# A change to a kernel

A Trainium2 kernel in raw Bass. Each change is traced through the code before it is run; then its result is given, and at the end why.

## The inputs

From the reference program:

~~~python
kernel_name = 'mk_gnn_preln_d1_gnn_r8_fca230'
_drawn_inputs = setup_inputs
def setup_inputs(seed: int=0):
    np.random.seed(seed)
    _w = jnp.asarray
    def _rec_inputs():
        import jax
        import jax.numpy as jnp
        _gk = jax.random.key(seed)
        x = -0.000202 + 1 * jax.random.normal(jax.random.fold_in(_gk, 1), (6250, 64), jnp.float32)
        _s = jax.random.randint(jax.random.fold_in(_gk, 2), (100000,), 0, 6250, jnp.int32)
        _d = jax.random.randint(jax.random.fold_in(_gk, 3), (100000,), 0, 6250, jnp.int32)
        _loop = jnp.arange(6250, dtype=jnp.int32)
        src = jnp.concatenate([_s, _d, _loop])
        dst = jnp.concatenate([_d, _s, _loop])
        _o = jnp.argsort(dst, stable=True)
        src = src[_o]
        dst = dst[_o]
        edge_attr_64 = -5.16925e-05 + 1.00005 * jax.random.normal(jax.random.fold_in(_gk, 11), (206250, 64), jnp.float32)
        return (x, src, dst, edge_attr_64)
    x, src, dst, edge_attr_64 = _rec_inputs()
    def _L0_gnn_setup():
        import jax, jax.numpy as jnp
        import numpy as np
        N_NODES = 12500
        N_EDGES = 200000
        D = 64
        key = jax.random.key(seed)
        ks = jax.random.split(key, 7)
        x = jax.random.normal(ks[0], (N_NODES, D), dtype=jnp.float32)
        edge_index = jax.random.randint(ks[1], (2, N_EDGES), 0, N_NODES, dtype=jnp.int64)
        edge_attr = jax.random.normal(ks[2], (N_EDGES, D), dtype=jnp.float32)
        s = 1.0 / np.sqrt(D)
        W1 = jax.random.normal(ks[3], (D, D), dtype=jnp.float32) * s
        b1 = jnp.zeros((D,), dtype=jnp.float32)
        W2 = jax.random.normal(ks[4], (D, D), dtype=jnp.float32) * s
        b2 = jnp.zeros((D,), dtype=jnp.float32)
        return {'x': x, 'edge_index': edge_index, 'edge_attr': edge_attr, 'W1': W1, 'b1': b1, 'W2': W2, 'b2': b2}
    _L0_gnn_all = _L0_gnn_setup()
    _L0_gnn_in = {k: v for k, v in _L0_gnn_all.items() if k in ('W1', 'b1', 'W2', 'b2')}
    del _L0_gnn_all
    return {'x': x, 'src': src, 'dst': dst, 'edge_attr_64': edge_attr_64, 'L0_gnn_W1': _L0_gnn_in['W1'], 'L0_gnn_b1': _L0_gnn_in['b1'], 'L0_gnn_W2': _L0_gnn_in['W2'], 'L0_gnn_b2': _L0_gnn_in['b2']}
def setup_inputs(seed=0):
    import zlib
    import numpy as np
    out = dict(_drawn_inputs(seed))
    spreads = {'L0_gnn_b1': (0.0, 0.8), 'L0_gnn_b2': (0.0, 0.8)}
    factors = {}
    for name, (base, spread) in spreads.items():
        noise = np.random.default_rng([zlib.crc32(name.encode()), seed]).standard_normal(out[name].shape)
        drawn = base * np.exp(spread * noise) if base else spread * noise
        out[name] = jnp.asarray(drawn.astype(out[name].dtype))
    for name, factor in factors.items():
        out[name] = (out[name] * factor).astype(out[name].dtype)
    return out
~~~

## The kernel

This version passes the check below. Parts that the changes do not touch are left out, as marked.

~~~python
from contextlib import ExitStack
import numpy as np
import concourse.bass as bass
from concourse import mybir
from concourse.alu_op_type import AluOpType as ALU
ACT = mybir.ActivationFunctionType
F32 = mybir.dt.float32
I32 = mybir.dt.int32
AX_X = mybir.AxisListType.X
P = 128
D = 64
EPS = 1e-5
N_NODES = 6250
N_EDGES = 206250
NODES_PER_PART = -(-N_NODES // P)
NODES_PAD = NODES_PER_PART * P
GROUP = 7
N_GROUPS = NODES_PER_PART // GROUP
assert N_GROUPS * GROUP == NODES_PER_PART
TILES_PER_CHUNK = 13
CHUNK = TILES_PER_CHUNK * P
N_CHUNKS = -(-N_EDGES // CHUNK)
EDGES_PAD = N_CHUNKS * CHUNK
SLOTS = 4
TURNS = N_CHUNKS // SLOTS
assert TURNS * SLOTS == N_CHUNKS
STEP = round(P * N_NODES / N_EDGES)
MARGIN = 2 * STEP
SPAN = 5 * STEP
WIN = (TILES_PER_CHUNK - 1) * STEP + SPAN
AGG_COLS = MARGIN + NODES_PAD + WIN
BLOCK = 64
N_BLOCKS = NODES_PAD // BLOCK
BANK = 512
TURN_ROWS = (4, GROUP - 4)
FIRST_HALF = 4
POOL_CENTRES = (1, 3, 5)
STEP_COLS = GROUP * P // 2
EARLY_GROUPS = N_GROUPS - 1
EARLY_NODES = EARLY_GROUPS * GROUP * P
LAST_ROWS = 3
PARTS = [range(g * GROUP, (g + 1) * GROUP) for g in range(EARLY_GROUPS)] + \
    [range(EARLY_GROUPS * GROUP, NODES_PER_PART - LAST_ROWS), range(NODES_PER_PART - LAST_ROWS, NODES_PER_PART)]
PENULT = EARLY_GROUPS
LAST = PENULT + 1
LAST_NODES = PARTS[LAST][0] * P
LAST_CHUNK = -(-LAST_NODES * N_EDGES // (N_NODES * CHUNK)) + 4
STEPS = [(part, start, start + STEP_COLS) for part in range(EARLY_GROUPS) for start in (0, STEP_COLS)] + \
    [(part, 0, len(PARTS[part]) * P) for part in (PENULT, LAST)]
EARLY_CHUNK = -(-EARLY_NODES * N_EDGES // (N_NODES * CHUNK)) + 4
EARLY_TURNS = range(28, TURNS)
assert SLOTS * EARLY_TURNS[0] <= EARLY_CHUNK + 2
PE_TILES = (3, 4, 3, 4)
PE_FIRST = (3, 3, 3, 4)
PE_LAST = ((3, 4, 3, 4), (3, 2, 3, 2), (2, 2, 2, 2))
PE_MAX = max(PE_TILES)
PE_TURN = sum(PE_TILES)
assert PE_FIRST[-1] == PE_TILES[-1] and PE_MAX == max(*PE_FIRST, *PE_LAST[0], *PE_LAST[1], *PE_LAST[2])
CAND = GROUP
KEY_BLOCKS = N_GROUPS
CAND_BANKS = 4
F16 = mybir.dt.float16
BF16 = mybir.dt.bfloat16
SCALE = 2048.0
assert D ** 0.5 * SCALE < 65504
ROUND = 1.5 * 2.0 ** 23
def pe_tiles(t, u):
    if isinstance(t, int):
        return PE_FIRST[u] if t == 0 else PE_LAST[t - EARLY_TURNS[0]][u] if t in EARLY_TURNS else PE_TILES[u]
    return PE_TILES[u]
def pool_tiles(t, u):
    return TILES_PER_CHUNK - pe_tiles(t, u)
def pe_before(t, u, i=0):
    if isinstance(t, int):
        return sum(pe_tiles(c // SLOTS, c % SLOTS) for c in range(t * SLOTS + u)) + i
    return t * PE_TURN + (sum(PE_FIRST) - PE_TURN + sum(PE_TILES[:u]) + i)
def pool_through(t, u):
    if isinstance(t, int):
        return sum(pool_tiles(k, u) for k in range(t + 1))
    return t * pool_tiles(1, u) + pool_tiles(0, u)
def cand_bank(t, u, i):
    if isinstance(t, int) and t == 0:
        return (sum(PE_FIRST[:u]) + i + PE_TURN - sum(PE_FIRST)) % CAND_BANKS
    if isinstance(t, int) and t in EARLY_TURNS:
        return (pe_before(t, u, i) - pe_before(EARLY_TURNS[0], 0)) % CAND_BANKS
    return (sum(PE_TILES[:u]) + i) % CAND_BANKS
def bank_uses_before(t, u, i):
    if isinstance(t, int):
        used = [pe_before(k // SLOTS, k % SLOTS, j) + 1 for k in range(t * SLOTS + u + 1)
                for j in range(pe_tiles(k // SLOTS, k % SLOTS))
                if (k < t * SLOTS + u or j < i) and cand_bank(k // SLOTS, k % SLOTS, j) == cand_bank(t, u, i)]
        return used[-1] if used else None
    place = sum(PE_TILES[:u]) + i
    same = [q for q in range(place) if q % CAND_BANKS == place % CAND_BANKS]
    if same:
        return pe_before(t, 0, same[-1] + 1)
    return pe_before(t, 0, [q for q in range(PE_TURN) if q % CAND_BANKS == place % CAND_BANKS][-1] + 1 - PE_TURN)
EARLY_AT = EARLY_CHUNK + 5
assert EARLY_AT + EARLY_GROUPS < N_CHUNKS and N_CHUNKS - SLOTS < LAST_CHUNK < N_CHUNKS
def early_first(c):
    return c - EARLY_AT if 0 <= c - EARLY_AT < EARLY_GROUPS else None
PENULT_STEP, LAST_STEP = len(STEPS) - 2, len(STEPS) - 1
def steps_through(part):
    return sum(p <= part for p, _, _ in STEPS)
def early_second(c):
    return early_first(c - 1)
def build(nc, x_rows, x_cols, src_t, src_keys, src_cands, dst_t, base_t, edges_t, w1, b1, w2, b2, out):
    h_table = nc.dram_tensor("h_table", [NODES_PAD, D], F32, kind="Internal").ap()
    h_store = h_table.rearrange("(a p b) d -> p a (b d)", a=N_GROUPS, p=P)
    key_table = nc.dram_tensor("key_table", [P, P * PE_MAX], F16, kind="Internal").ap()
    with ExitStack() as ctx:
        def sb(name, shape, dt=F32):
            return ctx.enter_context(nc.sbuf_tensor(name, shape, dt))
        def sem(name):
            return ctx.enter_context(nc.semaphore(name))
# ... lines 116 to 147 left out
        rel_min = sb("rel_min", [P, 1])
        low = sb("low", [P, 1])
        outside = sb("outside", [P, 1])
        outside_i = sb("outside_i", [1, 1], I32)
        idx = [sb(f"idx{u}", [P, TILES_PER_CHUNK], I32) for u in range(SLOTS)]
        edge = [sb(f"edge{u}", [P, TILES_PER_CHUNK, D]) for u in range(SLOTS)]
        gath = [sb(f"gath{u}", [P, TILES_PER_CHUNK, D]) for u in range(SLOTS)]
        msg = [sb(f"msg{u}", [P, TILES_PER_CHUNK, D]) for u in range(SLOTS)]
        onehot = [sb(f"onehot{u}", [P, TILES_PER_CHUNK, WIN]) for u in range(SLOTS)]
        src_k = sb("src_k", [P, P * PE_MAX], I32)
        key_h = sb("key_h", [P, P * PE_MAX], F16)
        src_c = sb("src_c", [P, N_CHUNKS, PE_MAX], I32)
        cand_mask = sb("cand_mask", [P, N_CHUNKS * PE_MAX, CAND])
        key_iota_i = sb("key_iota_i", [P, KEY_BLOCKS], I32)
        key_iota = sb("key_iota", [P, KEY_BLOCKS])
        table_hi = sb("table_hi", [P, KEY_BLOCKS, D, CAND], F16)
        table_lo = sb("table_lo", [P, KEY_BLOCKS, D, CAND], F16)
        key = [sb(f"key{u}", [P, P * PE_MAX], F16) for u in range(SLOTS)]
        keyhot = [sb(f"keyhot{i}", [P, KEY_BLOCKS, P * PE_MAX], F16) for i in range(2)]
        quot_k = [keyhot[0][:, 2 * i:2 * i + 2, :].rearrange("p a e -> p (a e)").bitcast(F32) for i in range(2)]
        scratch = x_sq[:, :, :].rearrange("p j d -> p (j d)")[:, 0:4 * N_CHUNKS * PE_MAX]
        src_cf, quot_c0, quot_c1, cand = [
            scratch[:, i * N_CHUNKS * PE_MAX:(i + 1) * N_CHUNKS * PE_MAX].rearrange("p (c r) -> p c r", r=PE_MAX)
            for i in range(4)]
        picked = [sb(f"picked{i}", [P, D, CAND]) for i in range(PE_MAX)]
        agg = sb("agg", [D, AGG_COLS])
        w1_sb = sb("w1_sb", [D, D])
        w2_sb = sb("w2_sb", [D + 1, D])
        b1_sb = sb("b1_sb", [D, 1])
        stray, stray_lo = [
            done.rearrange("p a b -> p (a b)")[:, 0:N_CHUNKS * TILES_PER_CHUNK]
            .rearrange("p (c r) -> p c r", r=TILES_PER_CHUNK) for done in (out_sb[:, :, :], cand_mask[:, :, :])]
        stray_rel = sb("stray_rel", [P, TILES_PER_CHUNK])
        stray_hot = keyhot[0][:, 0:4, :].rearrange("p a e -> p (a e)")[:, 0:2 * TILES_PER_CHUNK * BLOCK].bitcast(F32) \
            .rearrange("p (r w) -> p r w", w=BLOCK)
        ps = [ctx.enter_context(nc.psum_tensor(f"ps{i}", [P, BANK], F32)) for i in range(4)]
        ps_cand = [ctx.enter_context(nc.psum_tensor(f"ps_cand{i}", [P, BANK], F32)) for i in range(CAND_BANKS)]
# ... lines 185 to 202 left out
        summed_sq = sem("summed_sq")
        std_ready = sem("std_ready")
        h_ready = sem("h_ready")
        h_stored = sem("h_stored")
        turned = sem("turned")
        turned_copied = sem("turned_copied")
        outside_ready = sem("outside_ready")
        outside_counted = sem("outside_counted")
        flag_ready = sem("flag_ready")
        keys_made = sem("keys_made")
        keys_stored = sem("keys_stored")
        table_hi_made = sem("table_hi_made")
        table_made = sem("table_made")
        key_loaded = [sem(f"key_loaded{u}") for u in range(SLOTS)]
        keyhot_ready = sem("keyhot_ready")
        cands_ready = sem("cands_ready")
        masked = sem("masked")
        selected = sem("selected")
        idx_loaded = [sem(f"idx_loaded{u}") for u in range(SLOTS)]
        edge_loaded = [sem(f"edge_loaded{u}") for u in range(SLOTS)]
        gathered = [sem(f"gathered{u}") for u in range(SLOTS)]
        slot_taken = sem("slot_taken")
        summed = sem("summed")
        msg_ready = sem("msg_ready")
        onehot_ready = sem("onehot_ready")
        scattered = sem("scattered")
        accumulated = sem("accumulated")
        g_free = sem("g_free")
        g_idx_loaded = sem("g_idx_loaded")
        g_edge_loaded = sem("g_edge_loaded")
        g_gathered = sem("g_gathered")
# ... lines 234 to 239 left out
        g_accumulated = sem("g_accumulated")
        layer1_done = sem("layer1_done")
        z1_ready = sem("z1_ready")
        layer2_done = sem("layer2_done")
        out_ready = sem("out_ready")
# ... lines 245 to 250 left out
        def gather_rows(u, tiles, signal):
            for r in range(tiles):
                nc.gpsimd.indirect_dma_start(
                    out=gath[u][:, r, :], out_offset=None, in_=h_table,
                    in_offset=bass.IndirectOffsetOnAxis(ap=idx[u][:, r:r + 1], axis=0),
                ).then_inc(signal, 16)
        def window_hots(u):
            flat = onehot[u][:, :, :].rearrange("p r w -> p (r w)")
            def hots(r, whole):
                if whole:
                    return flat[:, r * (WIN - STEP):r * (WIN - STEP) + WIN], slice(0, WIN)
                return onehot[u][:, r, 0:SPAN], slice(r * STEP, r * STEP + SPAN)
            return hots
        def stray_hots(r, whole):
            return stray_hot[:, r, :], slice(0, BLOCK)
        def first(t):
            return isinstance(t, int) and t == 0
        def back(t, u, n):
            return (t, u - n) if u >= n else (t - 1, u - n + SLOTS)
        def iota_grid(n):
            return iota_f[:, 0:n].unsqueeze(1).to_broadcast([P, TILES_PER_CHUNK, n])
        def scatter(u, hots, bank, signal):
            for r in range(TILES_PER_CHUNK):
                hot, cols = hots(r, r in (0, TILES_PER_CHUNK - 1))
                last = nc.tensor.matmul(bank[0:D, cols], msg[u][:, r, :], hot, start=(r == 0),
                                        stop=(r == TILES_PER_CHUNK - 1))
            last.then_inc(signal, 1)
        def message(u):
            return nc.scalar.activation(msg[u][:, :, :], edge_sum, ACT.Relu)
        def centre(engine, g):
            return engine.tensor_tensor(x_a[:, group_rows(g), :], x_a[:, group_rows(g), :],
                                        row_mean[:, group_rows(g)].unsqueeze(2).to_broadcast([P, GROUP, D]),
                                        ALU.subtract)
        def group_rows(g):
            return slice(g * GROUP, (g + 1) * GROUP)
        def first_layer(k, bank, done, last_read):
            part, start, stop = STEPS[k]
            node = MARGIN + PARTS[part][0] * P
            if last_read is not None:
                nc.tensor.wait_ge(*last_read)
            nc.tensor.matmul(bank[0:D, 0:stop - start], w1_sb[:, :], agg[:, node + start:node + stop],
                             start=True, stop=True).then_inc(done, 1)
        def first_relu(k, bank, done, ready):
            part, start, stop = STEPS[k]
            nc.scalar.wait_ge(done, k + 1)
            nc.scalar.activation(z1[0:D, part % 2, start:stop], bank[0:D, 0:stop - start], ACT.Relu,
                                 bias=b1_sb[:, 0:1]).then_inc(ready, 1)
        def second_layer(part, bank, ready, done, last_read):
            nc.tensor.wait_ge(ready, steps_through(part))
            if last_read is not None:
                nc.tensor.wait_ge(*last_read)
            for i in range(len(PARTS[part])):
                last = nc.tensor.matmul(bank[:, i * D:(i + 1) * D], z1[:, part % 2, i * P:(i + 1) * P],
                                        w2_sb[:, :], start=True, stop=True)
            last.then_inc(done, 1)
        def part_rows(part):
            return slice(PARTS[part][0], PARTS[part][-1] + 1)
        def add_residual(part, bank, done, ready):
            nc.vector.wait_ge(done, part + 1)
            nc.vector.tensor_tensor(out_sb[:, part_rows(part), :], x_b[:, part_rows(part), :],
                                    bank[:, 0:len(PARTS[part]) * D].rearrange("p (j d) -> p j d", d=D),
                                    ALU.add).then_inc(ready, 1)
        def store_out(part, ready, stored):
            nc.sync.wait_ge(ready, part + 1)
            nc.sync.dma_start(out[:, part_rows(part), :], out_sb[:, part_rows(part), :]).then_inc(stored, 16)
        block = ctx.enter_context(nc.Block())
        @block.sync
        def _(sp):
# ... lines 319 to 326 left out
            for u in range(SLOTS):
                sp.dma_start(key[u][:, :], key_table[u].partition_broadcast(P)).then_inc(key_loaded[u], 16)
            for g in range(N_GROUPS):
                sp.wait_ge(h_ready, g + 1)
                sp.dma_start(h_store[:, g, :], h_a[:, group_rows(g), :].rearrange("p b d -> p (b d)")
                             ).then_inc(h_stored, 16)
            for u in range(SLOTS):
                sp.dma_start(edge[u][:, :, :], edges_t[u]).then_inc(edge_loaded[u], 16)
            sp.dma_start(b1_sb[:, :], b1).then_inc(weights_loaded, 16)
            sp.dma_start(w1_sb[:, :], w1).then_inc(weights_loaded, 16)
            sp.dma_start(w2_sb[0:D, :], w2).then_inc(weights_loaded, 16)
            sp.dma_start(w2_sb[D:D + 1, :], b2).then_inc(weights_loaded, 16)
            sp.dma_start(x_b[:, :, :], x_cols).then_inc(weights_loaded, 16)
            def load_chunk(t, u):
                row = bass.ds(t * SLOTS + u, 1)
                sp.wait_ge(keyhot_ready, t * SLOTS + (u + 1 - SLOTS))
                sp.dma_start(key[u][:, :], key_table[row].rearrange("c e -> (c e)").partition_broadcast(P)
                             ).then_inc(key_loaded[u], 16)
                sp.wait_ge(gathered[u], 16 * pool_through(t - 1, u) if isinstance(t, int) else
                           t * (16 * pool_tiles(1, u)) + 16 * (pool_tiles(0, u) - pool_tiles(1, u)))
                sp.dma_start(idx[u][:, :], src_t[row].rearrange("c p r -> (c p) r")).then_inc(idx_loaded[u], 16)
                sp.wait_ge(summed, t * SLOTS + (u + 1 - SLOTS))
                sp.dma_start(edge[u][:, :, :], edges_t[row].rearrange("c p r d -> (c p) r d")
                             ).then_inc(edge_loaded[u], 16)
            with sp.Fori(1, EARLY_TURNS[0]) as t:
                for u in range(SLOTS):
                    load_chunk(t, u)
            for t in EARLY_TURNS:
                for u in range(SLOTS):
                    load_chunk(t, u)
            for part in range(LAST):
                store_out(part, out_ready, out_stored)
            sp.wait_ge(flag_ready, 1)
            flag = sp.value_load(outside_i[0:1, 0:1], min_val=0, max_val=P)
            with sp.If(flag > 0):
                with sp.Fori(0, N_CHUNKS) as c:
                    sp.wait_ge(g_free, c + 1)
                    sp.dma_start(idx[0][:, :], src_t[bass.ds(c, 1)].rearrange("c p r -> (c p) r")).then_inc(g_idx_loaded, 16)
                    sp.dma_start(edge[0][:, :, :], edges_t[bass.ds(c, 1)].rearrange("c p r d -> (c p) r d")).then_inc(g_edge_loaded, 16)
                for part in range(LAST):
# ... lines 367 to 371 left out
        def _(pool):
            nc.gpsimd.iota(iota_i[:, :], [[1, P]], base=0, channel_multiplier=0).then_inc(iota_made, 1)
            nc.gpsimd.iota(iota_p[:, :], [[0, 1]], base=0, channel_multiplier=1).then_inc(iota_made, 1)
            nc.gpsimd.iota(key_iota_i[:, :], [[P, KEY_BLOCKS]], base=0, channel_multiplier=1).then_inc(iota_made, 1)
            nc.gpsimd.iota(tile_start[:, :], [[STEP, TILES_PER_CHUNK]], base=-MARGIN,
                           channel_multiplier=0).then_inc(iota_made, 1)
# ... lines 378 to 393 left out
            def gather_chunk(t, u):
                pool.wait_ge(idx_loaded[u], t * 16 + 16)
                pool.wait_ge(summed, t * SLOTS + (u + 1 - SLOTS))
                pool.sem_inc(slot_taken, 1)
                gather_rows(u, pool_tiles(t, u), gathered[u])
# ... lines 399 to 405 left out
            flag = pool.value_load(outside_i[0:1, 0:1], min_val=0, max_val=P)
            with pool.If(flag > 0):
                with pool.Fori(0, N_CHUNKS) as c:
                    pool.wait_ge(g_free, c + 1)
                    pool.wait_ge(g_idx_loaded, c * 16 + 16)
# ... lines 411 to 413 left out
        def _(act):
            for g in range(0, N_GROUPS, 2):
                act.dma_start(x_a[:, group_rows(g), :], x_rows[:, g, :, :]).then_inc(x_loaded[g], 16)
            act.dma_start(src_c[:, :, :], src_cands).then_inc(meta_loaded, 16)
            act.dma_start(dst_i[:, :, :], dst_t).then_inc(meta_loaded, 16)
            act.dma_start(base_i[:, :], base_t.partition_broadcast(P)).then_inc(meta_loaded, 16)
            act.wait_ge(consts_made, 1)
            nc.scalar.activation(root_seen[:, :], eps_col[:, :], ACT.Sqrt)
            for g in range(N_GROUPS):
                if g in POOL_CENTRES:
                    act.wait_ge(centred_by_pool, POOL_CENTRES.index(g) + 1)
                else:
                    act.wait_ge(centred, g + 1 - sum(k < g for k in POOL_CENTRES))
                nc.scalar.activation(x_sq[:, group_rows(g), :], x_a[:, group_rows(g), :], ACT.Square
                                     ).then_inc(squared, 1)
            for groups in (range(FIRST_HALF), range(FIRST_HALF, N_GROUPS)):
                j = slice(groups[0] * GROUP, (groups[-1] + 1) * GROUP)
                act.wait_ge(summed_sq, groups[-1] + 1)
                nc.scalar.activation(row_std[:, j], row_ssq[:, j], ACT.Sqrt, bias=eps_col[:, 0:1],
                                     scale=1.0 / D).then_inc(std_ready, 1)
            agg_rows = agg[0:D, MARGIN:MARGIN + NODES_PAD].rearrange("d (a p b) -> d a b p", a=N_GROUPS, b=GROUP)
            for g in range(N_GROUPS):
                act.wait_ge(h_ready, g + 1)
                nc.scalar.activation(table_hi[:, g, :, :], h_a[:, group_rows(g), :].rearrange("p b d -> p d b"),
                                     ACT.Copy, scale=SCALE).then_inc(table_hi_made, 1)
                for bank, n in enumerate(TURN_ROWS):
                    b = sum(TURN_ROWS[:bank])
                    act.wait_ge(turned, g * len(TURN_ROWS) + bank + 1)
                    nc.scalar.activation(agg_rows[:, g, b:b + n, :],
                                         ps[bank][0:D, 0:n * P].rearrange("d (b p) -> d b p", p=P),
                                         ACT.Copy).then_inc(turned_copied, 1)
            def round_chunk(t, u, between=None):
                act.wait_ge(summed, t * SLOTS + (u + 1))
                message(u).then_inc(msg_ready, 1)
                if between is not None:
                    for k in (2 * between, 2 * between + 1):
                        first_relu(k, ps[2 + k % 2], layer1_done, z1_ready)
            with act.Fori(0, EARLY_TURNS[0]) as t:
                for u in range(SLOTS):
                    round_chunk(t, u)
            act.wait_ge(table_made, N_GROUPS)
            act.wait_ge(masks_made, 1)
            nc.scalar.activation(z1[D:D + 1, :, :].rearrange("p k n -> p (k n)"),
                                 cand_mask[D:D + 1, :, :].rearrange("p t b -> p (t b)")[:, 0:4 * STEP_COLS],
                                 ACT.Copy, scale=0.0, bias=1.0).then_inc(ones_made, 1)
            act.wait_ge(weights_loaded, 16 * 5)
            for t in EARLY_TURNS:
                for u in range(SLOTS):
                    round_chunk(t, u, early_first(t * SLOTS + u + 1))
            first_relu(PENULT_STEP, ps[2], layer1_done, z1_ready)
            act.wait_ge(flag_ready, 1)
            flag = act.value_load(outside_i[0:1, 0:1], min_val=0, max_val=P)
            with act.If(flag > 0):
                with act.Fori(0, N_CHUNKS) as c:
                    act.wait_ge(g_summed, c + 1)
                    message(0).then_inc(g_msg, 1)
                for k in range(LAST_STEP):
                    first_relu(k, ps[k % 2], again_layer1, again_z1)
            first_relu(LAST_STEP, ps[2], layer1_done, z1_ready)
        @block.vector
        def _(dve):
            steps = [0]
            def then(ins):
                steps[0] += 1
                ins.then_inc(dve_step, 1)
                dve.wait_ge(dve_step, steps[0])
            nc.vector.memset(ones_col[:, :], 1.0)
            for u in range(SLOTS):
                nc.vector.memset(onehot[u][:, :, SPAN:], 0.0).then_inc(zeros_made, 1)
            nc.vector.memset(eps_col[:, :], EPS).then_inc(consts_made, 1)
            dve.wait_ge(iota_made, 3)
            nc.vector.tensor_copy(key_iota[:, :], key_iota_i[:, :])
            nc.vector.tensor_copy(iota_pf[:, :], iota_p[:, :])
            then(nc.vector.tensor_copy(iota_f[:, :], iota_i[:, :]))
            nc.vector.tensor_scalar(ident[:, :], iota_f[:, :], iota_pf[:, 0:1], None,
                                    ALU.is_equal).then_inc(ident_made, 1)
            def quotient(out, steps_of, n):
                then(nc.vector.tensor_scalar(steps_of[0], n, 1.0 / CAND, -(CAND // 2) / CAND, ALU.mult, ALU.add))
                then(nc.vector.tensor_scalar(steps_of[1], steps_of[0], ROUND, None, ALU.add))
                return nc.vector.tensor_scalar(out, steps_of[1], -ROUND, None, ALU.add)
            dve.wait_ge(keys_loaded, 16)
            quotient(key_h[:, :], quot_k, src_k[:, :]).then_inc(keys_made, 1)
            def compare_keys(t, u):
                n = pe_tiles(t, u) * P
                dve.wait_ge(key_loaded[u], t * 16 + 16)
                if u >= 2 or not first(t):
                    dve.wait_ge(cands_ready, pe_before(*back(t, u, 1)))
                for a in range(KEY_BLOCKS):
                    last = nc.vector.tensor_scalar(keyhot[u % 2][:, a, 0:n], key[u][:, P * PE_MAX - n:],
                                                   key_iota[:, a:a + 1], 1.0 / SCALE, ALU.is_equal, ALU.mult)
                last.then_inc(keyhot_ready, 1)
            def means(g):
                dve.wait_ge(dve_sums, g + 1)
                nc.vector.tensor_scalar(row_mean[:, group_rows(g)], row_sum[:, group_rows(g)], 1.0 / D, None,
                                        ALU.mult).then_inc(mean_ready, 1)
                if g not in POOL_CENTRES:
                    dve.wait_ge(mean_ready, g + 1)
                    centre(nc.vector, g).then_inc(centred, 1)
            for g in range(N_GROUPS):
                dve.wait_ge(x_loaded[g], 16)
                nc.vector.tensor_reduce(row_sum[:, group_rows(g)], x_a[:, group_rows(g), :], AX_X,
                                        ALU.add).then_inc(dve_sums, 1)
                if g >= 1:
                    means(g - 1)
            means(N_GROUPS - 1)
            for g in range(N_GROUPS):
# ... lines 520 to 522 left out
            for half, groups in enumerate((range(FIRST_HALF), range(FIRST_HALF, N_GROUPS))):
# ... lines 524 to 526 left out
                for g in groups:
                    dve.wait_ge(squared, g + 1)
                    nc.vector.scalar_tensor_tensor(
                        out=h_a[:, group_rows(g), :], in0=x_a[:, group_rows(g), :], scalar=0.0,
                        in1=row_rstd[:, group_rows(g)].unsqueeze(2).to_broadcast([P, GROUP, D]),
                        op0=ALU.max, op1=ALU.mult).then_inc(h_ready, 1)
            compare_keys(0, 0)
            for g in range(N_GROUPS):
                dve.wait_ge(table_hi_made, g + 1)
                nc.vector.scalar_tensor_tensor(out=table_lo[:, g, :, :],
                                               in0=h_a[:, group_rows(g), :].rearrange("p b d -> p d b"), scalar=SCALE,
                                               in1=table_hi[:, g, :, :], op0=ALU.mult, op1=ALU.subtract
                                               ).then_inc(table_made, 1)
            def candidate_masks(chunks):
                tiles = slice(chunks.start * PE_MAX, chunks.stop * PE_MAX)
                n = tiles.stop - tiles.start
                return nc.vector.tensor_tensor(cand_mask[:, tiles, :],
                                               cand[:, chunks, :].rearrange("p c r -> p (c r)").unsqueeze(2)
                                               .to_broadcast([P, n, CAND]),
                                               iota_f[:, 0:CAND].unsqueeze(1).to_broadcast([P, n, CAND]),
                                               ALU.is_equal)
            def candidate_numbers():
                then(nc.vector.tensor_copy(src_cf[:, :, :], src_c[:, :, :]))
                then(quotient(quot_c0[:, :, :], (quot_c0[:, :, :], quot_c1[:, :, :]), src_cf[:, :, :]))
                then(nc.vector.scalar_tensor_tensor(out=cand[:, :, :], in0=quot_c0[:, :, :], scalar=-float(CAND),
                                                    in1=src_cf[:, :, :], op0=ALU.mult, op1=ALU.add))
            def largest_place():
                then(nc.vector.tensor_reduce(rel_max[:, :], rel[:, :, :], mybir.AxisListType.XY, ALU.max))
            def smallest_place():
                then(nc.vector.tensor_reduce(rel_min[:, :], rel[:, :, :], mybir.AxisListType.XY, ALU.min))
            def outside_edges():
# ... lines 558 to 566 left out
                nc.vector.scalar_tensor_tensor(out=outside[:, :], in0=last_base[:, :],
                                               scalar=float(LAST_NODES + MARGIN), in1=outside_1[:, :],
                                               op0=ALU.is_lt, op1=ALU.max).then_inc(outside_ready, 1)
            def combine(t, u, between=None):
                c = t * SLOTS + u
                for i in range(pe_tiles(t, u)):
                    buf = cand_bank(t, u, i)
                    mask = cand_mask[:, bass.ds(c * PE_MAX + (PE_MAX - pe_tiles(t, u) + i), 1), :]
                    dve.wait_ge(cands_ready, pe_before(t, u, i) + 1)
                    nc.vector.tensor_tensor(picked[i][:, :, :],
                                            ps_cand[buf][:, 0:D * CAND].rearrange("p (d b) -> p d b", b=CAND),
                                            mask.to_broadcast([P, D, CAND]), ALU.mult).then_inc(masked, 1)
                if between is not None:
                    add_residual(between, ps[3], layer2_done, out_ready)
                for i in range(pe_tiles(t, u)):
                    dve.wait_ge(masked, pe_before(t, u, i) + 1)
                    nc.vector.tensor_reduce(gath[u][:, pool_tiles(t, u) + i, :], picked[i][:, :, :], AX_X,
                                            ALU.add).then_inc(selected, 1)
                nc.vector.tensor_tensor(onehot[u][:, :, 0:SPAN], iota_grid(SPAN),
                                        rel[:, bass.ds(c, 1), :].rearrange("p c r -> p (c r)").unsqueeze(2)
                                        .to_broadcast([P, TILES_PER_CHUNK, SPAN]),
                                        ALU.is_equal).then_inc(onehot_ready, 1)
            def sum_edges(t, u):
                dve.wait_ge(edge_loaded[u], t * 16 + 16)
                dve.wait_ge(gathered[u], 16 * pool_through(t, u) if isinstance(t, int) else
                            t * (16 * pool_tiles(1, u)) + 16 * pool_tiles(0, u))
                dve.wait_ge(selected, pe_before(t, u, pe_tiles(t, u)))
                if u > 0 or not first(t):
                    dve.wait_ge(msg_ready, t * SLOTS + u)
                nc.vector.tensor_tensor(edge_sum, gath[u][:, :, :], edge[u][:, :, :],
                                        ALU.add).then_inc(summed, 1)
            def window_base(t, u):
                return dve.value_load(base_i[0:1, bass.ds(t * SLOTS + u, 1)], min_val=0, max_val=N_NODES - 1)
            def accumulate(t, u, base=None):
                if base is None:
                    base = window_base(t, u)
                dve.wait_ge(scattered, t * SLOTS + u + 1)
                dve.wait_ge(accumulated, t * SLOTS + u + 1)
                nc.vector.tensor_tensor(agg[:, bass.ds(base, WIN)], agg[:, bass.ds(base, WIN)],
                                        ps[u % 2][0:D, 0:WIN], ALU.add).then_inc(accumulated, 1)
            def chunk(t, u, since=4, between=None):
                if since > 0:
                    compare_keys(t, u)
                if since >= 1:
                    combine(*back(t, u, 1), between)
                if since >= 1:
                    sum_edges(*back(t, u, 1))
                if since >= 4:
                    accumulate(*back(t, u, 4))
            dve.wait_ge(meta_loaded, 16 * 3)
            candidate_numbers()
            then(candidate_masks(slice(0, SLOTS)))
            dve.wait_ge(places_made, 1)
            compare_keys(0, 1)
            combine(0, 0)
            candidate_masks(slice(SLOTS, N_CHUNKS)).then_inc(masks_made, 1)
            sum_edges(0, 0)
            chunk(0, 2, since=2)
            chunk(0, 3, since=3)
            nc.vector.memset(agg[0:D, 0:MARGIN], 0.0)
            dve.wait_ge(turned_copied, N_GROUPS * len(TURN_ROWS))
            nc.vector.memset(agg[0:D, MARGIN + NODES_PAD:], 0.0).then_inc(accumulated, 1)
            with dve.Fori(1, EARLY_TURNS[0]) as t:
                for u in range(SLOTS):
                    chunk(t, u)
            dve.wait_ge(weights_loaded, 16 * 5)
            for t in EARLY_TURNS:
                for u in range(SLOTS):
                    chunk(t, u, between=early_second(t * SLOTS + u - 1))
                    if t == EARLY_TURNS[0] and u < 3:
                        (largest_place, smallest_place, outside_edges)[u]()
                    if (t, u) == (EARLY_TURNS[0], 3):
                        dve.wait_ge(outside_counted, 1)
                        nc.vector.tensor_copy(outside_i[0:1, 0:1], ps[2][0:1, 0:1]).then_inc(flag_ready, 1)
            combine(TURNS - 1, SLOTS - 1)
            bases = [window_base(TURNS - 1, u) for u in range(SLOTS)]
            sum_edges(TURNS - 1, SLOTS - 1)
            accumulate(TURNS - 1, 0, bases[0])
            accumulate(TURNS - 1, 1, bases[1])
            for u in range(2, SLOTS):
                accumulate(TURNS - 1, u, bases[u])
            dve.wait_ge(accumulated, 1 + N_CHUNKS)
            add_residual(PENULT, ps[3], layer2_done, out_ready)
            dve.wait_ge(flag_ready, 1)
            flag = dve.value_load(outside_i[0:1, 0:1], min_val=0, max_val=P)
            with dve.If(flag > 0):
# ... lines 653 to 658 left out
                nc.vector.scalar_tensor_tensor(out=stray_lo[:, :, :], in0=dst_i[:, :, :], scalar=1.0,
                                               in1=stray[:, :, :], op0=ALU.add, op1=ALU.mult).then_inc(g_step, 1)
                dve.wait_ge(g_step, 3)
                nc.vector.tensor_scalar(stray[:, :, :], stray_lo[:, :, :], -1.0, None, ALU.add).then_inc(g_step, 1)
                dve.wait_ge(g_step, 4)
                nc.vector.memset(stray_lo[:, 0, 0:1], 0.0).then_inc(g_free, 1)
                with dve.Fori(0, N_CHUNKS) as c:
                    nc.vector.tensor_copy(stray_rel[:, :],
                                          stray[:, bass.ds(c, 1), :].rearrange("p c r -> p (c r)")).then_inc(g_step, 1)
# ... lines 668 to 672 left out
                    nc.vector.memset(stray_lo[:, 0, 0:1], 0.0).then_inc(g_free, 1)
                    with dve.Fori(0, N_BLOCKS) as b:
                        done = c * N_BLOCKS + b
                        dve.wait_ge(g_step, done + c + 5)
# ... lines 677 to 683 left out
                        block = bass.ds(b * BLOCK + MARGIN, BLOCK)
                        nc.vector.tensor_tensor(agg[:, block], agg[:, block], ps[0][0:D, 0:BLOCK], ALU.add).then_inc(g_accumulated, 1)
                        dve.wait_ge(g_accumulated, done + 1)
                for part in range(LAST):
                    add_residual(part, ps[2 + part % 2], again_layer2, again_out)
            add_residual(LAST, ps[0], layer2_done, out_ready)
        @block.tensor
        def _(pe):
            def turn_h():
                pe.wait_ge(ident_made, 1)
                for g in range(N_GROUPS):
                    pe.wait_ge(h_ready, g + 1)
                    for bank, n in enumerate(TURN_ROWS):
                        if g >= 1:
                            pe.wait_ge(turned_copied, (g - 1) * len(TURN_ROWS) + bank + 1)
                        for i in range(n):
                            last = nc.tensor.transpose(ps[bank][0:D, i * P:(i + 1) * P],
                                                       h_a[:, g * GROUP + sum(TURN_ROWS[:bank]) + i, :], ident[:, :])
                        last.then_inc(turned, 1)
            def candidates(t, u, between=None):
                c = t * SLOTS + u
                pe.wait_ge(keyhot_ready, c + 1)
                for i in range(pe_tiles(t, u)):
                    if i == 1 and between is not None:
                        second_layer(between, ps[3], z1_ready, layer2_done, None)
                    bank = ps_cand[cand_bank(t, u, i)]
                    uses = bank_uses_before(t, u, i)
                    if uses is not None:
                        pe.wait_ge(masked, uses)
                    for a in range(KEY_BLOCKS):
                        if first(t) and u == 0 and i == 0:
                            pe.wait_ge(table_made, a + 1)
                        for half in (table_hi, table_lo):
                            last = nc.tensor.matmul(bank[:, 0:D * CAND], keyhot[u % 2][:, a, i * P:(i + 1) * P],
                                                    half[:, a, :, :].rearrange("p d b -> p (d b)"),
                                                    start=(a == 0 and half is table_hi),
                                                    stop=(a == KEY_BLOCKS - 1 and half is table_lo))
                    last.then_inc(cands_ready, 1)
            def scatter_chunk(t, u):
                c = t * SLOTS + u
                pe.wait_ge(onehot_ready, c + 1)
                if u >= 2 or not first(t):
                    pe.wait_ge(accumulated, c)
                pe.wait_ge(msg_ready, c + 1)
                scatter(u, window_hots(u), ps[u % 2], scattered)
            turn_h()
            candidates(0, 0)
            pe.wait_ge(zeros_made, SLOTS)
            candidates(0, 1)
            candidates(0, 2)
            pe.wait_ge(turned_copied, N_GROUPS * len(TURN_ROWS))
            candidates(0, 3)
            scatter_chunk(0, 0)
            with pe.Fori(1, EARLY_TURNS[0]) as t:
                for u in range(SLOTS):
                    candidates(t, u)
                    scatter_chunk(*back(t, u, 3))
            for t in EARLY_TURNS:
                for u in range(SLOTS):
                    c = t * SLOTS + u
                    candidates(t, u, early_second(c))
                    scatter_chunk(*back(t, u, 3))
                    if (t, u) == (EARLY_TURNS[0], 2):
                        pe.wait_ge(outside_ready, 1)
                        nc.tensor.matmul(ps[2][0:1, 0:1], outside[:, :], ones_col[:, :], start=True,
                                         stop=True).then_inc(outside_counted, 1)
                    g = early_first(c)
                    if g == 0:
                        pe.wait_ge(accumulated, 1 + EARLY_CHUNK)
                        pe.wait_ge(flag_ready, 1)
                        pe.wait_ge(weights_loaded, 16 * 5)
                        pe.wait_ge(ones_made, 1)
                    if g is not None:
                        for k in (2 * g, 2 * g + 1):
                            first_layer(k, ps[2 + k % 2], layer1_done, (out_ready, g) if k % 2 and g else None)
            scatter_chunk(TURNS - 1, 1)
            pe.wait_ge(accumulated, 1 + LAST_CHUNK)
            first_layer(PENULT_STEP, ps[2], layer1_done, None)
            scatter_chunk(TURNS - 1, 2)
            scatter_chunk(TURNS - 1, 3)
            second_layer(PENULT, ps[3], z1_ready, layer2_done, (out_ready, EARLY_GROUPS))
            flag = pe.value_load(outside_i[0:1, 0:1], min_val=0, max_val=P)
            pe.wait_ge(accumulated, 1 + N_CHUNKS)
            with pe.If(flag > 0):
                with pe.Fori(0, N_CHUNKS) as c:
                    pe.wait_ge(g_msg, c + 1)
                    pe.sem_inc(g_begun, 1)
                    with pe.Fori(0, N_BLOCKS) as b:
                        pe.wait_ge(g_onehot, c * N_BLOCKS + b + 1)
                        scatter(0, stray_hots, ps[0], g_scattered)
                pe.wait_ge(g_accumulated, N_CHUNKS * N_BLOCKS)
                for part in range(LAST):
                    for k in range(steps_through(part - 1), steps_through(part)):
                        first_layer(k, ps[k % 2], again_layer1, (again_z1, k - 1) if k >= 2 else None)
                    second_layer(part, ps[2 + part % 2], again_z1, again_layer2,
                                 (again_out, part - 1) if part >= 2 else None)
                pe.wait_ge(again_z1, LAST_STEP)
                pe.wait_ge(again_out, LAST)
            first_layer(LAST_STEP, ps[2], layer1_done, None)
            second_layer(LAST, ps[0], z1_ready, layer2_done, None)
def kernel(x, src, dst, edge_attr_64, L0_gnn_W1, L0_gnn_b1, L0_gnn_W2, L0_gnn_b2):
# ... lines 785 to 813 left out
    args = [nc.dram_tensor(name, a.shape, mybir.dt.from_np(a.dtype), kind="ExternalInput").ap()
            for name, a in arrays.items()]
    args.append(nc.dram_tensor("out", [P, NODES_PER_PART, D], F32, kind="ExternalOutput").ap())
# ... lines 817 to 820 left out
~~~

## The check

Each version is built for the chip and then run in the instruction-level simulator with its race detector on. The run must end, and the outputs must be finite and agree with the reference within bounds. A version can fail by a data race, a semaphore race, a deadlock, NaN or inf, wrong values, a read of memory that it has not written, or a refusal by the build. The simulator fills memory that was never written with NaN and refuses most reads of bytes that still belong to an earlier tile.

## Change 1, to the kernel above

~~~diff
--- before.py
+++ after.py
@@ -160,6 +160,8 @@
         cand_mask = sb("cand_mask", [P, N_CHUNKS * PE_MAX, CAND])
         key_iota_i = sb("key_iota_i", [P, KEY_BLOCKS], I32)
         key_iota = sb("key_iota", [P, KEY_BLOCKS])
+        key_bias = sb("key_bias", [P, KEY_BLOCKS])
+        hot_bias = sb("hot_bias", [P, 1])
         table_hi = sb("table_hi", [P, KEY_BLOCKS, D, CAND], F16)
         table_lo = sb("table_lo", [P, KEY_BLOCKS, D, CAND], F16)
         key = [sb(f"key{u}", [P, P * PE_MAX], F16) for u in range(SLOTS)]
@@ -215,6 +217,8 @@
         table_made = sem("table_made")
         key_loaded = [sem(f"key_loaded{u}") for u in range(SLOTS)]
         keyhot_ready = sem("keyhot_ready")
+        key_distances = sem("key_distances")
+        key_bias_made = sem("key_bias_made")
         cands_ready = sem("cands_ready")
         masked = sem("masked")
         selected = sem("selected")
@@ -442,15 +446,27 @@
                     nc.scalar.activation(agg_rows[:, g, b:b + n, :],
                                          ps[bank][0:D, 0:n * P].rearrange("d (b p) -> d b p", p=P),
                                          ACT.Copy).then_inc(turned_copied, 1)
-            def round_chunk(t, u, between=None):
+            def compare_keys(t, u):
+                n = pe_tiles(t, u) * P
+                act.wait_ge(key_loaded[u], t * 16 + 16)
+                act.wait_ge(cands_ready, pe_before(*back(t, u, 1)))
+                for a in range(KEY_BLOCKS):
+                    last = nc.scalar.activation(keyhot[u % 2][:, a, 0:n], key[u][:, P * PE_MAX - n:], ACT.Abs,
+                                                bias=key_bias[:, a:a + 1])
+                last.then_inc(key_distances, 1)
+                act.wait_ge(key_distances, t * SLOTS + (u + 1 - SLOTS))
+                nc.scalar.activation(keyhot[u % 2][:, :, 0:n], keyhot[u % 2][:, :, 0:n], ACT.Relu,
+                                     bias=hot_bias[:, 0:1], scale=-1.0 / SCALE).then_inc(keyhot_ready, 1)
+            def make_message(t, u):
                 act.wait_ge(summed, t * SLOTS + (u + 1))
                 message(u).then_inc(msg_ready, 1)
-                if between is not None:
-                    for k in (2 * between, 2 * between + 1):
-                        first_relu(k, ps[2 + k % 2], layer1_done, z1_ready)
-            with act.Fori(0, EARLY_TURNS[0]) as t:
-                for u in range(SLOTS):
-                    round_chunk(t, u)
+            act.wait_ge(key_bias_made, 1)
+            for u in range(2):
+                make_message(0, u)
+            with act.Fori(1, EARLY_TURNS[0]) as t:
+                for u in range(SLOTS):
+                    compare_keys(t, u)
+                    make_message(*back(t, u, 2))
             act.wait_ge(table_made, N_GROUPS)
             act.wait_ge(masks_made, 1)
             nc.scalar.activation(z1[D:D + 1, :, :].rearrange("p k n -> p (k n)"),
@@ -459,7 +475,14 @@
             act.wait_ge(weights_loaded, 16 * 5)
             for t in EARLY_TURNS:
                 for u in range(SLOTS):
-                    round_chunk(t, u, early_first(t * SLOTS + u + 1))
+                    compare_keys(t, u)
+                    make_message(*back(t, u, 2))
+                    part = early_first(t * SLOTS + u - 1)
+                    if part is not None:
+                        for k in (2 * part, 2 * part + 1):
+                            first_relu(k, ps[2 + k % 2], layer1_done, z1_ready)
+            for u in range(2, SLOTS):
+                make_message(TURNS - 1, u)
             first_relu(PENULT_STEP, ps[2], layer1_done, z1_ready)
             act.wait_ge(flag_ready, 1)
             flag = act.value_load(outside_i[0:1, 0:1], min_val=0, max_val=P)
@@ -483,6 +506,8 @@
             nc.vector.memset(eps_col[:, :], EPS).then_inc(consts_made, 1)
             dve.wait_ge(iota_made, 3)
             nc.vector.tensor_copy(key_iota[:, :], key_iota_i[:, :])
+            nc.vector.memset(hot_bias[:, :], 1.0 / SCALE)
+            nc.vector.tensor_scalar(key_bias[:, :], key_iota_i[:, :], -1.0, None, ALU.mult).then_inc(key_bias_made, 1)
             nc.vector.tensor_copy(iota_pf[:, :], iota_p[:, :])
             then(nc.vector.tensor_copy(iota_f[:, :], iota_i[:, :]))
             nc.vector.tensor_scalar(ident[:, :], iota_f[:, :], iota_pf[:, 0:1], None,
@@ -605,7 +630,7 @@
                 nc.vector.tensor_tensor(agg[:, bass.ds(base, WIN)], agg[:, bass.ds(base, WIN)],
                                         ps[u % 2][0:D, 0:WIN], ALU.add).then_inc(accumulated, 1)
             def chunk(t, u, since=4, between=None):
-                if since > 0:
+                if first(t):
                     compare_keys(t, u)
                 if since >= 1:
                     combine(*back(t, u, 1), between)
~~~

### Trace

1. Hunks in order.
 - New SBUF tensors `key_bias` [128,7] and `hot_bias` [128,1], 32 bytes per partition together; the space sum is skipped.
 - New semaphores `key_distances`, `key_bias_made`.
 - ScalarE: `round_chunk` is replaced by `compare_keys` (seven `Abs` into `keyhot[u % 2]`, then one in-place `Relu` that increments `keyhot_ready`) and `make_message`. Messages 0 and 1 come before the loop, messages c-2 inside it, the last two after it.
 - ScalarE early turns: `first_relu` moves behind message c-2, with `early_first(t * SLOTS + u - 1)`.
 - VectorE: a memset of `hot_bias` and a `tensor_scalar` into `key_bias` that increments `key_bias_made`.
 - VectorE `chunk`: `if since > 0` becomes `if first(t)`, so VectorE compares chunks 0 to 3 only, and ScalarE compares from chunk 4.

2. Are the new operands legal and written first? `hot_bias` is set, then `key_bias` made, both after `dve.wait_ge(iota_made, 3)`, which covers `key_iota_i`. ScalarE waits `key_bias_made` >= 1. The increment sits on the later of the two VectorE instructions, in a strict FIFO. Both biases are [128,1] fp32 in SBUF, as an ACTIVATE takes. `key` is fp16 in SBUF. Closed by `act.wait_ge(key_bias_made, 1)`.

3. Is the arithmetic the same one-hot? Keys and iota values lie between 0 and 895 (6*128+127), so |key - iota| is an integer below 2048 and exact in fp16. `Relu(-d/2048 + 1/2048)` gives 1/2048 for d=0, exactly 0 for d=1 and 0 beyond. The old line gave `is_equal` times 1/2048. Values agree.

4. Is the in-place `Relu` ordered behind the seven `Abs`? `key_distances` is incremented once per chunk, by ScalarE alone, starting at chunk 4. For (1,0) the wait is 4+1-4 = 1; for (1,1) it is 2; for (28,0) it is 109, and chunks 4 to 112 are 109 chunks. The count agrees, and ScalarE's strict FIFO puts the earlier six before the seventh.

5. Is `keyhot[u % 2]` free when ScalarE writes it? Chunk 4 waits `cands_ready` >= `pe_before(0,3)` = 3+3+3 = 9, so candidates of chunk 2, the last reader of `keyhot[0]`, are complete. Chunk 5 waits 13, after candidates of chunk 3. For a middle chunk c the wait covers everything through c-2. `key[u]` is reloaded by SP only after `keyhot_ready` >= c-3, and ScalarE first waits `key_loaded[u]` >= t*16+16. The buffer side closes for a counting semaphore whose n-th increment belongs to chunk n-1.

6. Does that premise hold? `keyhot_ready` now has two producers: VectorE's four `last.then_inc(keyhot_ready, 1)` for chunks 0 to 3, and ScalarE's `Relu` from chunk 4. PE waits `pe.wait_ge(keyhot_ready, c + 1)`, so chunk 3 waits for 4. The question is whether ScalarE's first increment must come after VectorE's fourth.
 ScalarE's path to it is:
 - `make_message(0, 1)` waits `summed` >= 2. That increment is `sum_edges(0,1)`, inside VectorE's `chunk(0, 2)`, ahead of `chunk(0, 3)`, whose first act is `compare_keys(0,3)`. It gives no order after the fourth increment.
 - `key_loaded[0]` >= 32: SP's load for (1,0) waits `keyhot_ready` >= 4+0+1-4 = 1. It gives none.
 - `cands_ready` >= 9: candidates of chunk 2, which need `keyhot_ready` >= 3 and some `masked` counts.
 - `key_distances` >= 1: ScalarE's own.

7. Could the `masked` waits inside candidates(0,2) carry the order? With `cand_bank` for t=0 the place is shifted by 14-13 = 1: chunk 0 uses banks 1,2,3, chunk 1 uses 0,1,2, chunk 2 uses 3,0,1. The waits for chunk 2 are thus `masked` >= 3, 4 and 5. The fifth is the second product of `combine(0,1)`, issued in `chunk(0, 2)`, again before `compare_keys(0,3)`. No chain reaches VectorE's fourth increment.

8. What follows? After VectorE's `summed` reaches 2, ScalarE may run message 1, the seven `Abs` and the `Relu` of chunk 4, while VectorE is still in `compare_keys(0,3)`. ScalarE writes `keyhot[0]`, VectorE writes `keyhot[1]`. Nothing orders the two increments, so `keyhot_ready` = 4 can be reached by ScalarE's chunk 4 instead of VectorE's chunk 3. PE's wait for 4 would then read `keyhot[1]` unfinished. SP's `load_chunk(1, 3)` waits 3+1 = 4 as well and could overwrite `key[3]`. By likely timing VectorE finishes first (fp16 compares of 512 columns against seven `Abs` of 384 columns plus a 2688-column `Relu` at 0.83 ns per element), so values probably come out right; but that is speed, not order. The Trainium skill's overview page says engines run in parallel and synchronise only through semaphores, so speed closes nothing.

9. Later turns: from chunk 5 ScalarE waits `cands_ready` >= 13, which needs candidates(0,3). From there all increments come from ScalarE, in its own order. The ambiguity is confined to the hand-over.

10. Does anything hang? In VectorE's chunk c, `combine(c-1)` needs keyhot c-1, and `sum_edges(c-1)` needs `msg_ready` >= c-1, message c-2. ScalarE issues compare(c) before message(c-2). Compare(c) needs candidates through c-2, and these need only keyhot c-2 and combines already reachable. Message c-2 needs `summed` >= c-1, made in chunk c-1. PE runs candidates(c), then scatter(c-3), whose message is one trip earlier. No cycle. The tail sends messages 126-style last two through `range(2, SLOTS)`, and `msg_ready` stays one per chunk.

11. Correction of wording in step 10: the tail is simply u = 2 and 3 of turn TURNS-1, the two that c-2 leaves over. Two messages before the loop, one per chunk from chunk 4, two at the end: the total is N_CHUNKS.

12. Early turns: `first_relu` for part g runs at chunk c'+1, where c' is the chunk at which PE issues `first_layer`. PE's `second_layer` sits in candidates(c'+1) behind i=0, waiting `z1_ready`; ScalarE gets there after compare(c'+1), which needs candidates only through c'-1. No cycle.

13. Is `msg[u]` free for message c? `summed` >= c+1 comes in VectorE's chunk c+1, after `accumulate(c-4)` in chunk c waited for `scattered` >= c-3. Closed. Parts of `kernel` and `outside_edges` are left out and bear on none of this.

14. Weighing: values, operands and buffers hold, and no hang was found. The one fault is `keyhot_ready`, incremented by two engines with no order between VectorE's fourth and ScalarE's first, while PE and SP wait for exactly 4. Expected failure: the detector reports a semaphore race at the hand-over from chunk 3 to chunk 4. A data race on `keyhot[1]` is its consequence and ranks behind.

Verdict before the run: it fails with a semaphore race (chance of passing: 10 in 100).

### Result

The version failed with a semaphore race.

~~~text
SemaphoreRace: Activation (I-1192) increments semaphore 141:keyhot_ready from 4 to 5 and is not ordered after PE (I-2914)'s wait for it >= 4, which can be met by DVE (I-1690) (incremented it to 4) and also by this update: on hardware the wait may pass after either.
~~~

## Trying a fix

Steps 6 and 8 found it: Activation's I-1192 is chunk 4's `Relu`, DVE's I-1690 chunk 3's fourth increment, PE's I-2914 the wait for 4. ScalarE must wait for VectorE's four; one wait before its loop also covers SP's `load_chunk(1, 3)`.

~~~diff
--- before.py
+++ after.py
@@ -464,4 +464,5 @@
             for u in range(2):
                 make_message(0, u)
+            act.wait_ge(keyhot_ready, SLOTS)
             with act.Fori(1, EARLY_TURNS[0]) as t:
                 for u in range(SLOTS):
~~~

Before this wait passes only VectorE can increment `keyhot_ready`, so 4 means its four compares, and every ScalarE increment follows them. The new risk is a deadlock: `compare_keys(0, 3)` needs `cands_ready` >= 6 and `sum_edges(0, 1)`, which needs message 0, and both messages precede the wait. Later increments come from ScalarE alone. The remaining doubt is a second fault that the first one hid in the changed order of ScalarE. Chance of passing: 90 in 100.

The patched version passed the check.

The run confirms that the hand-over is ordered and that the build, the values and termination hold in the simulator; the patched version was not run on a chip. The patch cures the fault and keeps the ScalarE compare. It orders slightly more than the count needs: chunk 4's seven `Abs` now also wait for VectorE's compare of chunk 3, although only the `Relu` increments. A wait ahead of that first `Relu` would leave them free.

## Why change 1 failed

A wait for a count that could also be met by an increment that it did not count, in place of one that it counted, is safe only if that increment is ordered after the wait, or after the increments that it counted. The message applies this rule to two engines raising one semaphore. Before the change all increments of `keyhot_ready` came from VectorE in its own order, so each count named one chunk. A chip could read `keyhot[1]` unfinished, since engines synchronise only through semaphores; whether its timing would allow it was not run.

The trace in hindsight. Step 6 decided it, by following each of ScalarE's waits, and step 7 closed the last route: the `masked` waits 3, 4 and 5 recount correctly. Step 8's 384 and 2688 columns hold.

Step 8 is wrong that SP could overwrite `key[3]` too early. SP reaches `load_chunk(1, 3)` only behind the wait of `load_chunk(1, 2)` for `summed` >= 3. VectorE makes that increment in `sum_edges(0, 2)`, behind `compare_keys(0, 3)` in its own queue. The exposed buffer was `keyhot[1]`, which PE reads; the patch's wait was not needed to protect `key[3]`.

Step 10 is wrong in "126-style last two": `N_CHUNKS` is 124, so they are chunks 122 and 123; step 11 withdraws the phrase without the numbers.

Steps 2 and 4 infer completion from the FIFO order of VectorE and ScalarE; no run tested that inference alone.

Step 8's timing was a guess, and it did not carry the verdict. The first result settles the order doubt only. Hang and values are answered in the simulator for the patched version, which keeps the ScalarE compare.

To carry over. When work that increments a counting semaphore moves to another engine part-way through, take each wait for one of the old engine's counts. Check that the new engine's first increment is ordered after that wait, or after the increments that the wait counts. Otherwise add a wait that gives this order, or give each engine its own semaphore and rebase the counts.
